# A change to a kernel

A Trainium2 kernel in raw Bass. Each change is traced through the code before it is run; then its result is given, and at the end why.

## The inputs

From the reference program:

~~~python
kernel_name = 'mk_xattn_seq_d2_seqx_r8_74cde1'
~~~

The reference program's inputs, by name, type and shape:

~~~text
x: float32 [16, 128, 256]
ctx_2048: float32 [16, 128, 256]
mask_1x1xSxS2_fc1: float32 [1, 1, 128, 128]
mask_Bx1xSxS2_ff1: float32 [16, 1, 128, 128]
L0_xattn_ln1_s: float32 [256]
L0_xattn_ln1_b: float32 [256]
L0_xattn_w_qkv: float32 [256, 768]
L0_xattn_b_qkv: float32 [768]
L0_xattn_w_ao: float32 [256, 256]
L0_xattn_b_ao: float32 [256]
L0_xattn_ln2_s: float32 [256]
L0_xattn_ln2_b: float32 [256]
L0_xattn_w_q: float32 [256, 256]
L0_xattn_b_q: float32 [256]
L0_xattn_w_kv: float32 [256, 512]
L0_xattn_b_kv: float32 [512]
L0_xattn_w_co: float32 [256, 256]
L0_xattn_b_co: float32 [256]
L0_xattn_ln3_s: float32 [256]
L0_xattn_ln3_b: float32 [256]
L0_xattn_w1: float32 [256, 1024]
L0_xattn_b1: float32 [1024]
L0_xattn_w2: float32 [1024, 256]
L0_xattn_b2: float32 [256]
L1_xattn_ln1_w: float32 [256]
L1_xattn_ln1_b: float32 [256]
L1_xattn_ln2_w: float32 [256]
L1_xattn_ln2_b: float32 [256]
L1_xattn_maa_x: float32 [256]
L1_xattn_maa_w1: float32 [256, 160]
L1_xattn_maa_w2: float32 [5, 32, 256]
L1_xattn_maa_stack: float32 [5, 256]
L1_xattn_time_decay: float32 [256]
L1_xattn_decay_w1: float32 [256, 64]
L1_xattn_decay_w2: float32 [64, 256]
L1_xattn_faaaa: float32 [32, 8]
L1_xattn_Wr: float32 [256, 256]
L1_xattn_Wk: float32 [256, 256]
L1_xattn_Wv: float32 [256, 256]
L1_xattn_Wg: float32 [256, 256]
L1_xattn_Wo: float32 [256, 256]
L1_xattn_gn_w: float32 [256]
L1_xattn_gn_b: float32 [256]
L1_xattn_ffn_maa_k: float32 [256]
L1_xattn_ffn_maa_r: float32 [256]
L1_xattn_ffn_Wk: float32 [256, 256]
L1_xattn_ffn_Wr: float32 [256, 256]
L1_xattn_ffn_Wv: float32 [256, 256]
~~~

## The kernel

This version passes the check below. Parts that the changes do not touch are left out, as marked.

~~~python
from contextlib import ExitStack
import numpy as np
import concourse.bass as bass
from concourse import mybir
F32 = mybir.dt.float32
I32 = mybir.dt.int32
ALU = mybir.AluOpType
ACT = mybir.ActivationFunctionType
AX_X = mybir.AxisListType.X
B, T, C = 16, 128, 256
P = 128
CT = C // P
NH, HD = 16, 16
RH, RS = 32, 8
F = 4 * C
FT = F // P
MIX, ME = 5, 32
# ... lines 18 to 20 left out
WEIGHTS = [("qkv", CT * 3 * C), ("ao", CT * C), ("q", CT * C), ("kv", CT * 2 * C), ("co", CT * C),
# ... lines 22 to 24 left out
W_AT, W_END = {}, 0
for _name, _n in WEIGHTS:
    W_AT[_name] = W_END
    W_END += _n
W_CUT1, W_CUT2 = W_AT["w1"], W_AT["o"]
COLS = [("ln1_s", 2), ("ln1_b", 2), ("bq0", 2), ("bk0", 2), ("ln2_s", 2), ("ln2_b", 2), ("bq1", 2), ("bk1", 2),
        ("ln3_s", 2), ("ln3_b", 2), ("b1", 8), ("r1_w", 2), ("r1_b", 2), ("maa_x", 2), ("stack", 10), ("td", 2),
        ("u", 2), ("r2_w", 2), ("r2_b", 2), ("fmk", 2), ("fmr", 2)]
C_AT, C_END = {}, 0
for _name, _n in COLS:
    C_AT[_name] = C_END
    C_END += _n
ROWS = ["bv0", "ao", "bv1", "co", "b2", "gn_w", "gn_b"]
K_ID, K_SEL, K_PAR, K_POW, K_END = 0, P, P + 32, P + 34, P + 35
DVE_ADDS = [(0, 1), (0, 3), (1, 3)]
POOL_ADDS = [(a, g) for a in range(2) for g in range(GRP) if (a, g) not in DVE_ADDS]
MIX_TURNS = [(1, 4), (0, 3), (2,)]
SP_ORDER = [
    ("b_wspread", 0, 3), ("d_store", 0, 5), ("b_vstore", 0, 3), ("a_load", 0, 0), ("b_vspread", 0, 3)]
PE_ORDER = [
# ... lines 45 to 51 stand in the diff
    ("a_prob_turn", (0, 0), 0), ("a_query", 1, 1), ("d_yturn", 0, 4), ("a_prob_turn", (0, 1), 0), ("a_scores", 1, 1),
    ("d_out", 0, 4), ("b_turn", 0, 2), ("a_prob_turn", (0, 2), 0), ("b_mlp1", 0, 2)]
DVE_ORDER = [
# ... lines 55 to 91 left out
def build(nc, x, enc, mask_self, mask_cross, weights, cols, rows, consts, out):
    spill = nc.dram_tensor("values_by_head", [2, CT, P, T], F32, kind="Internal").ap()
    with ExitStack() as ctx:
        def sb(name, shape):
            return ctx.enter_context(nc.sbuf_tensor(name, [P, *shape], F32))
# ... lines 97 to 103 left out
        W = sb("W", [W_END])
# ... lines 105 to 107 left out
        CST = sb("CST", [K_END])
        KB = sb("KB", [2, 2, CT])
        GNC = sb("GNC", [2, CT])
        A_ST, A_MV, A_RS = sb("A_ST", [6]), sb("A_MV", [2]), sb("A_RS", [1])
        A_N = sb("A_N", [C])
        A_LT = sb("A_LT", [CT, T])
        ENC = sb("ENC", [C])
        A_ET = sb("A_ET", [CT, T])
        QT = sb("QT", [CT, T])
# ... lines 117 to 125 left out
        B_LT = sb("B_LT", [CT, T])
        HG = sb("HG", [FT, T])
        XN, SX, XX = sb("XN", [CT, T + 1]), sb("SX", [CT, T]), sb("XX", [CT, T])
        MT = sb("MT", [CT, T])
# ... lines 130 to 135 stand in the diff
        V8, VC = sb("V8", [CT, RS, T]), sb("VC", [CT, T])
        G = sb("G", [C])
# ... lines 138 to 143 stand in the diff
        GM, GV, GE = sb("GM", [RH]), sb("GV", [RH]), sb("GE", [RH])
        GY, GT = sb("GY", [RH]), sb("GT", [RH])
        YA, YT = sb("YA", [CT, T]), sb("YT", [CT, T])
        D_ST, D_MV, D_RS = sb("D_ST", [6]), sb("D_MV", [2]), sb("D_RS", [1])
        D_N = sb("D_N", [C])
        XM, SM, XK, XR = sb("XM", [CT, T + 1]), sb("SM", [CT, T]), sb("XK", [CT, T]), sb("XR", [CT, T])
        RL, KK = sb("RL", [CT, T]), sb("KK", [CT, T])
        RR = sb("RR", [C])
        PS_S = pb("PS_S", [4, GH, T])
        PS_T = pb("PS_T", [512])
        PS_B = pb("PS_B", [2, 512])
        PS_D = pb("PS_D", [512])
        def sem(name):
            return ctx.enter_context(nc.semaphore(name))
# ... lines 158 to 164 left out
        a_ln = sem("a_ln")
# ... lines 166 to 197 left out
        b_ln = sem("b_ln")
# ... lines 199 to 207 left out
        b_mt = sem("b_mt")
        b_m2ps = sem("b_m2ps")
        b_mix = sem("b_mix")
# ... lines 211 to 229 left out
        d_rk = sem("d_rk")
        d_cps = sem("d_cps")
        d_ow = sem("d_ow")
        d_cv = sem("d_cv")
# ... lines 234 to 271 left out
        in_wb = sem("in_wb")
        in_mw = sem("in_mw")
        in_wd = sem("in_wd")
        set_col = sem("set_col")
        set_dve = sem("set_dve")
# ... lines 277 to 280 left out
        set_bo = sem("set_bo")
        set_rows = sem("set_rows")
# ... lines 283 to 288 stand in the diff
        hsel = CST[:, K_SEL:K_SEL + P // RS]
        hsel32 = CST[:, K_SEL:K_SEL + 32]
        BVT = HG[:, 0:2 * CT, :].rearrange("p (k t) n -> p k t n", t=CT)
        spread = PS_T[:, C:2 * C]
        turns, values, keys, queries = (PS_S[:, k].rearrange("p j n -> p (j n)")[:, 0:C] for k in range(4))
        def w(name, kt, n, lo, hi):
            at = W_AT[name] + kt * n
            return W[:, at + lo:at + hi]
        def col(name, k=0, n=1):
            return COL[:, C_AT[name] + k:C_AT[name] + k + n]
        def row(name):
            return ROW[:, ROWS.index(name), :]
        def over_tokens(ap, n, m=T):
            return ap.unsqueeze(2).to_broadcast([P, n, m])
        def over_heads(ap):
            return ap.unsqueeze(1).to_broadcast([P, GH, T])
        def heads(ap):
            return ap.rearrange("p (h d) -> p h d", d=RS)
        def tiles(ap):
            return ap.rearrange("p (t n) -> p t n", t=CT)
# ... lines 309 to 320 left out
        def later(b, a=0):
            return b > 0 or a > 0
# ... lines 323 to 326 left out
        def _(sp):
            sp.dma_start(X[:, 0, :], x[0]).then_inc(in_first, 16)
            sp.dma_start(CST[:, :], consts).then_inc(in_first, 16)
            sp.dma_start(CRAW[0:C_END, :], cols).then_inc(in_first, 16)
            sp.dma_start(W[:, 0:W_AT["ao"]], weights[:, 0:W_AT["ao"]]).then_inc(in_wq, 16)
            sp.dma_start(ROW[:, :, :], rows.unsqueeze(0).to_broadcast([P, len(ROWS), C])).then_inc(in_rows, 16)
            sp.dma_start(MASK[:, B, :], mask_self).then_inc(in_rows, 16)
            sp.dma_start(W[:, W_AT["ao"]:W_CUT1], weights[:, W_AT["ao"]:W_CUT1]).then_inc(in_wa, 16)
            sp.dma_start(ENC[:, :], enc[0]).then_inc(in_enc, 16)
# ... lines 336 to 345 stand in the diff
                    sp.dma_start(S0[:, :, t, :],
# ... lines 347 to 352 stand in the diff
            def b_vstore(b, _):
                sp.wait_ge(b_v, b + 1)
                sp.dma_start(spill[b % 2].rearrange("t p n -> p t n"), VC[:, :, :]).then_inc(b_vst, 16)
            def b_vspread(b, _):
                sp.wait_ge(b_vst, 16 * b + 16)
                sp.wait_ge(d_a, 2 * b)
                for t in range(CT):
                    src = spill[b % 2, t].rearrange("(h d) n -> h (d n)", d=RS).unsqueeze(1)
                    sp.dma_start(V8[:, t].rearrange("p d n -> p (d n)"), src.to_broadcast([P // RS, RS, RS * T]))\
                      .then_inc(b_v8, 16)
            def b_wspread(b, _):
                sp.wait_ge(b_ew, b + 1)
                sp.wait_ge(d_s, 2 * b)
                for t in range(CT):
                    sp.dma_start(W8[:, t], EW[:, t, :].unsqueeze(1).to_broadcast([P, RS, T])).then_inc(b_w8, 16)
            def a_load(b, _):
                if later(b):
                    sp.wait_ge(a_encps, b)
                    sp.dma_start(ENC[:, :], enc[b]).then_inc(in_enc, 16)
# ... lines 372 to 374 left out
            sp.wait_ge(stored, 16 * B)
        @block.tensor
        def _(pe):
            pe.wait_ge(in_first, IN_FIRST)
            pe.transpose(PS_D[:, 0:C_END], CRAW[0:C_END, :], CST[0:C_END, K_ID:K_ID + C_END]).then_inc(set_col, 1)
            def turn(dst, src):
                for t in range(CT):
                    last = pe.transpose(dst[:, t * P:(t + 1) * P], src[:, t * P:(t + 1) * P], ident)
                return last
            def to_channels(dst, name, n, lo, rhs, count=CT):
                for m in range(count):
                    for kt in range(CT):
                        last = pe.matmul(dst[:, m * T:(m + 1) * T], w(name, kt, n, lo + m * P, lo + (m + 1) * P),
                                         rhs[:, kt, 0:T], start=(kt == 0), stop=(kt == CT - 1))
                return last
            def to_tokens(dst, name, n, lo, lhs):
# ... lines 391 to 396 stand in the diff
                pe.wait_ge(a_masked, 4 * nr(b, 1) - 2)
                turn(values, ENC).then_inc(a_encps, 1)
            def a_turn(b, a):
                pe.wait_ge(a_nrm, nr(b, a) + 1)
                pe.wait_ge(a_masked, max(4 * nr(b, a) - 3, 0))
                turn(turns, A_N).then_inc(a_lnps, 1)
            def a_val(b, a):
                pe.wait_ge(a_masked, max(4 * nr(b, a) - 2, 0))
                if a:
                    if not later(b):
                        pe.wait_ge(in_wa, IN_WA)
                    pe.wait_ge(a_enc, b + 1)
                    to_tokens(values, "kv", 2 * C, C, A_ET).then_inc(a_vps, 1)
                else:
                    if not later(b):
                        pe.wait_ge(in_wq, IN_WQ)
                    pe.wait_ge(a_ln, nr(b, a) + 1)
                    to_tokens(values, "qkv", 3 * C, 2 * C, A_LT).then_inc(a_vps, 1)
            def a_key(b, a):
# ... lines 416 to 419 left out
                else:
                    if not later(b):
                        pe.wait_ge(in_wq, IN_WQ)
                    pe.wait_ge(a_ln, nr(b, a) + 1)
                    to_channels(keys, "qkv", 3 * C, C, A_LT).then_inc(a_kps, 1)
            def a_query(b, a):
                if not later(b, a):
                    pe.wait_ge(in_wq, IN_WQ)
# ... lines 428 to 433 stand in the diff
                    if not later(b):
                        pe.wait_ge(in_rows, IN_ROWS)
                        pe.wait_ge(set_dve, 2)
                        for k in range(2):
                            last = turn(PS_D[:, k * C:(k + 1) * C], row(f"bv{k}"))
                        last.then_inc(set_bv, 1)
            def a_scores(b, a):
# ... lines 441 to 443 left out
                for t in range(CT):
                    for g in range(GRP):
                        at = slice(32 * g, 32 * g + 32)
                        last = pe.matmul(PS_S[:, g, 2 * t:2 * t + 2, :], QT[at, t, :], KP[at, :, t, :],
# ... lines 448 to 450 left out
                if not later(b, a):
                    pe.wait_ge(in_wa, IN_WA)
# ... lines 453 to 458 stand in the diff
                if g == 0:
                    pe.wait_ge(a_res, nr(b, a))
# ... lines 461 to 475 left out
            def a_out(b, a):
                pe.wait_ge(a_ctx, nr(b, a) + 1)
                if not later(b, a):
                    pe.wait_ge(in_wa, IN_WA)
                to_tokens(PS_T[:, C:2 * C], "co" if a else "ao", C, 0, CTX).then_inc(a_ops, 1)
            def b_turn(b, k):
# ... lines 482 to 485 left out
                    pe.wait_ge(b_wd, b)
                turn(PS_B[:, 0, 0:C], B_N).then_inc(b_lnps, 1)
# ... lines 488 to 493 stand in the diff
            def b_mlp2(b, k):
                pe.wait_ge(b_hg, 2 * b + k + 1)
                for kt in range(k * FT // 2, (k + 1) * FT // 2):
                    last = pe.matmul(PS_B[:, 1, 0:C], HG[:, kt, :], w("w2", kt, C, 0, C),
                                     start=(kt == 0), stop=(kt == FT - 1))
                if k:
# ... lines 500 to 506 stand in the diff
                last.then_inc(b_m1ps, 1)
            def b_low2(b, n):
# ... lines 509 to 526 stand in the diff
                pe.wait_ge(b_mix, 3 * b + 2)
                if not later(b):
                    pe.wait_ge(set_wd1, 1)
                for kt in range(CT):
                    last = pe.matmul(PS_B[:, 1, 0:T], WD1[:, kt, :], MX[:, 1, kt, :],
                                     start=(kt == 0), stop=(kt == CT - 1))
                last.then_inc(b_d1ps, 1)
            def b_keyrec(b, k):
                if k:
                    to_channels(PS_B[:, 0, C:2 * C], "r", C, 0, MX[:, 3]).then_inc(b_krps, 1)
                else:
                    pe.wait_ge(b_mx, 3 * b + 2)
                    pe.wait_ge(b_mix, 3 * b + 3)
# ... lines 540 to 546 left out
            def b_valgate(b, k):
                if k:
                    to_channels(PS_B[:, 0, C:2 * C], "g", C, 0, MX[:, 4]).then_inc(b_vgps, 1)
# ... lines 550 to 553 left out
            def d_own(b, _):
                if not later(b):
                    pe.wait_ge(set_rows, 1)
                    for k, name in enumerate(("gn_w", "gn_b")):
                        last = turn(PS_D[:, k * C:(k + 1) * C], row(name))
                    last.then_inc(set_gn, 1)
                    pe.wait_ge(set_gnc, 1)
                pe.wait_ge(d_rk, b + 1)
                pe.wait_ge(b_v, b + 1)
                pe.wait_ge(d_f, b)
# ... lines 564 to 570 stand in the diff
                pe.wait_ge(d_cv, b + 1)
                pe.wait_ge(d_rs, 2 * b + 2)
                for t in range(CT):
                    for half in range(2):
                        at = 32 * (2 * t + half)
                        last = pe.matmul(PS_D[at:at + 32, :], hsel32,
# ... lines 577 to 584 left out
            def d_yturn(b, _):
                pe.wait_ge(d_n, b + 1)
                turn(PS_D[:, 0:C], O).then_inc(d_yps, 1)
            def d_out(b, _):
# ... lines 589 to 591 left out
                to_tokens(PS_D[:, 0:C], "o", C, 0, YT).then_inc(d_wops, 1)
            def d_turn(b, _):
                pe.wait_ge(d_nrm, b + 1)
                turn(PS_D[:, 0:C], D_N).then_inc(d_lnps, 1)
            def d_keyrec(b, k):
                pe.wait_ge(d_xkr, 2 * b + k + 1)
                if k:
                    to_tokens(PS_D[:, C:2 * C], "fr", C, 0, XR).then_inc(d_krps, 1)
                else:
                    to_channels(PS_D[:, 0:C], "fk", C, 0, XK)
            def d_val(b, _):
                pe.wait_ge(d_kk, b + 1)
                pe.wait_ge(d_rr, b + 1)
                if not later(b):
                    pe.wait_ge(set_fv, 1)
                to_tokens(PS_D[:, 0:C], "fv", C, 0, KK).then_inc(d_fps, 1)
            pieces = named(a_enc_turn, a_turn, a_val, a_key, a_query, a_scores, a_prob_turn, a_pv,
                           a_out,
                           b_turn, b_mlp1, b_mlp2, b_low1, b_low2, b_decay1, b_keyrec, b_decay2, b_valgate,
                           d_own, d_read, d_oturn, d_yturn, d_out, d_turn, d_keyrec, d_val)
            for i in range(B + LAG):
                run(pieces, PE_ORDER, i)
# ... lines 614 to 619 stand in the diff
            dve.wait_ge(in_first, IN_FIRST)
# ... lines 621 to 628 stand in the diff
            def moments(n, stat, var, ST, MV):
                dve.wait_ge(stat, n + 1)
                dve.bn_aggr(MV[:, :], ST[:, :]).then_inc(var, 1)
            def a_stats(b, a):
                if a:
                    dve.wait_ge(a_res, nr(b, 0) + 1)
                elif b == 1:
# ... lines 636 to 651 left out
            def d_normal(b, _):
                dve.wait_ge(d_rstd, b + 1)
                dve.wait_ge(d_lnps, b)
# ... lines 655 to 661 stand in the diff
                dve.wait_ge(a_score, 4 * nr(b, a) + g + 1)
                if not later(b, a) and g == 0:
                    dve.wait_ge(in_rows, IN_ROWS)
                if nr(b, a) > 1:
                    dve.wait_ge(a_turned, 4 * nr(b, a) + g - 7)
                if not later(b) and a and g == 0:
                    dve.wait_ge(in_rest, IN_REST)
                mask = MASK[:, b, :] if a else MASK[:, B, :]
                dve.tensor_tensor(SC[:, nr(b, a) % 2, g], PS_S[:, g], over_heads(mask), ALU.mult).then_inc(a_masked, 1)
                if not later(b, a) and g == 0:
# ... lines 672 to 696 left out
            def a_context(b, a):
                dve.wait_ge(a_rb, nr(b, a) + 1)
                dve.wait_ge(a_ops, nr(b, a))
                dve.tensor_tensor(CTX[:, :, :], tiles(PS_T[:, 0:C]), RB[:, :, :], ALU.mult).then_inc(a_ctx, 1)
            def a_sum(b, a):
                dve.wait_ge(a_ops, nr(b, a) + 1)
                dve.wait_ge(a_bias, nr(b, a) + 1)
                dve.tensor_tensor(X[:, b, :], PS_T[:, C:2 * C], X[:, b, :], ALU.add).then_inc(a_res, 1)
            def b_stats(b, k):
                if k:
                    dve.wait_ge(b_res, b + 1)
                else:
                    dve.wait_ge(a_res, nr(b, 1) + 1)
                dve.wait_ge(b_var, 2 * b + k)
                row_stats(b, b_stat, B_ST)
            def b_moments(b, k):
                dve.wait_ge(b_nrm, 2 * b + k)
                moments(2 * b + k, b_stat, b_var, B_ST, B_MV)
            def b_sum(b, _):
                dve.wait_ge(b_dnps, b + 1)
                dve.wait_ge(b_bias, b + 1)
                dve.tensor_tensor(X[:, b, :], PS_B[:, 1, 0:C], X[:, b, :], ALU.add).then_inc(b_res, 1)
            def b_mixed(b, _):
                dve.wait_ge(b_sx, b + 1)
                for t in range(CT):
                    last = dve.scalar_tensor_tensor(XX[:, t, :], SX[:, t, :], col("maa_x", t), XN[:, t, 1:T + 1],
# ... lines 723 to 735 stand in the diff
                dve.scalar_tensor_tensor(G[:, :], TG[:, :], 1.0, PS_B[:, 0, C:2 * C], ALU.add, ALU.mult)\
                    .then_inc(b_g, 1)
            def d_outer(b, t):
# ... lines 739 to 742 left out
                k = KR[:, 0, t, 0:T - 1].unsqueeze(1).to_broadcast([P, RS, T - 1])
                dve.tensor_tensor(AJ[:, t, :, 1:T], V8[:, t, :, 0:T - 1], k, ALU.mult).then_inc(d_a, 1)
            def d_scan(b, t):
# ... lines 746 to 749 left out
                dve.tensor_tensor_scan(SS[:, t].rearrange("p d n -> p (d n)"), W8[:, t].rearrange("p d n -> p (d n)"),
                                       AJ[:, t].rearrange("p d n -> p (d n)"), 0.0, ALU.mult, ALU.add)\
# ... lines 752 to 761 stand in the diff
                dve.tensor_tensor(SS[:, 0], SS[:, 0], r, ALU.mult).then_inc(d_rs, 1)
            def d_own(b, _):
                if not later(b):
                    dve.wait_ge(set_gn, 1)
# ... lines 766 to 777 stand in the diff
                o = PS_D[:, :].rearrange("p (j t e h) -> p t h e j", j=4, t=CT, e=2)
                for t in range(CT):
                    last = dve.tensor_tensor(O[:, t * P:(t + 1) * P].rearrange("p (h e j) -> p h e j", e=2, j=4),
                                             o[:, t, 0:P // RS],
                                             CV[:, t * P:(t + 1) * P].rearrange("p (h e j) -> p h e j", e=2, j=4),
                                             ALU.add)
                last.then_inc(d_o, 1)
            def d_means(b, _):
                dve.wait_ge(d_o, b + 1)
                dve.tensor_reduce(GM[:, :], heads(O[:, :]), AX_X, ALU.add).then_inc(d_m, 1)
            def d_centre(b, _):
                dve.wait_ge(d_m, b + 1)
                dve.scalar_tensor_tensor(heads(O[:, :]), over_tokens(GM[:, :], RH, RS), -1.0 / RS, heads(O[:, :]),
                                         ALU.mult, ALU.add).then_inc(d_cen, 1)
            def d_spread(b, _):
                dve.wait_ge(d_sq, b + 1)
                dve.tensor_reduce(GV[:, :], heads(OQ[:, :]), AX_X, ALU.add).then_inc(d_v, 1)
            def d_guess(b, step):
                if step == 0:
                    dve.wait_ge(d_v, b + 1)
                    dve.tensor_scalar(GE[:, :], GV[:, :], 1.0 / RS, EPS, ALU.mult, ALU.add).then_inc(d_gr, 1)
# ... lines 799 to 802 left out
                else:
                    dve.wait_ge(d_gr, 12 * b + 2)
                    dve.tensor_scalar(GY[:, :].bitcast(I32), GT[:, :].bitcast(I32), -1.0, float(0x5F3759DF),
                                      ALU.mult, ALU.add).then_inc(d_gr, 1)
            def d_newton(b, arg):
# ... lines 808 to 812 left out
                elif step == 1:
                    dve.tensor_tensor(GT[:, :], GT[:, :], GY[:, :], ALU.mult).then_inc(d_gr, 1)
# ... lines 815 to 823 left out
            def d_sum(b, _):
                dve.wait_ge(d_wops, b + 1)
                dve.tensor_tensor(X[:, b, :], PS_D[:, 0:C], X[:, b, :], ALU.add).then_inc(d_res, 1)
# ... lines 827 to 833 left out
            def d_mixed(b, k):
                dve.wait_ge(d_sx, b + 1)
                dst, name = ((XK, "fmk"), (XR, "fmr"))[k]
# ... lines 837 to 840 left out
            def d_mixing(b, _):
                dve.wait_ge(d_rr, b + 1)
                dve.wait_ge(d_fps, b + 1)
                dve.scalar_tensor_tensor(RR[:, :], RR[:, :], 1.0, PS_D[:, 0:C], ALU.add, ALU.mult).then_inc(d_f, 1)
# ... lines 845 to 852 left out
        def _(act):
            act.wait_ge(in_first, IN_FIRST)
            act.wait_ge(set_dve, 3)
            def turned(dst, src, s, bias):
                for t in range(CT):
                    last = act.activation(dst[:, t, :], src[:, t * T:(t + 1) * T], ACT.Identity,
                                          bias=col(bias, t), scale=col(s, t))
                return last
            def a_enc_copy(b, _):
                act.wait_ge(a_encps, b + 1)
                act.wait_ge(a_prev, b)
                if later(b):
                    act.wait_ge(a_vps, nr(b - 1, 1) + 1)
                    act.wait_ge(a_kps, nr(b - 1, 1) + 1)
# ... lines 867 to 873 stand in the diff
                v = values.rearrange("p (h q d) -> p h q d", q=2, d=HD)
                for q in range(2):
                    last = act.activation(VP[:, nr(b, a) % 2, :, q, q * HD:(q + 1) * HD], v[:, :, q, :], ACT.Copy)
                last.then_inc(a_v, 1)
            def a_key(b, arg):
                a, par = arg
                act.wait_ge(a_kps, nr(b, a) + 1)
                for t in range(CT):
                    last = act.activation(KP[:, par, t, :], keys[:, t * T:(t + 1) * T], ACT.Identity,
                                          bias=KB[:, a, par, t:t + 1], scale=CST[:, K_PAR + par:K_PAR + par + 1])
                last.then_inc(a_k, 1)
                if not later(b, a) and par:
# ... lines 886 to 891 stand in the diff
                if g == 0 and half == 0:
                    act.wait_ge(a_inv, max(nr(b, a) - 1, 0))
                for j in range(half * GH // 2, (half + 1) * GH // 2):
                    h, k = GH * g + j, NH // 2 * (j // 2) + 2 * g + j % 2
                    last = act.activation(SC[:, nr(b, a) % 2, g, j, :], SC[:, nr(b, a) % 2, g, j, :], ACT.Exp, bias=NMX[:, nr(b, a) % 2, h:h + 1],
# ... lines 897 to 899 left out
            def a_prob_copy(b, arg):
                a, g = arg
                act.wait_ge(a_turned, 4 * nr(b, a) + g + 1)
# ... lines 903 to 908 stand in the diff
                    .then_inc(a_wide, 1)
            def a_spread(b, a):
                act.wait_ge(a_pvps, nr(b, a) + 1)
                act.wait_ge(a_ctx, nr(b, a))
                act.activation(RB[:, :, :], tiles(spread), ACT.Copy).then_inc(a_rb, 1)
            def b_scale(b, k):
                act.wait_ge(b_lnps, 2 * b + k + 1)
                if k:
                    act.wait_ge(b_xx, b)
# ... lines 918 to 935 stand in the diff
            def b_keyrec(b, _):
                act.wait_ge(b_krps, b + 1)
                act.wait_ge(d_rs, 2 * b)
                act.wait_ge(d_rk, b)
                act.activation(KR[:, :, :, :].rearrange("p a t n -> p (a t n)"), PS_B[:, 0, :], ACT.Copy)\
                    .then_inc(b_kr, 1)
            def b_decay2(b, _):
                act.wait_ge(b_d2ps, b + 1)
                for t in range(CT):
                    last = act.activation(DW[:, t, :], PS_B[:, 1, t * T:t * T + T], ACT.Exp, bias=col("td", t))
                last.then_inc(b_wd, 1)
            def b_decays(b, _):
                act.wait_ge(b_wd, b + 1)
                act.wait_ge(b_w8, 32 * b)
                act.activation(EW[:, :, 1:T], DW[:, :, 0:T - 1], ACT.Exp, scale=-1.0).then_inc(b_ew, 1)
            def b_values(b, _):
# ... lines 952 to 954 left out
                act.activation(VC[:, :, :], tiles(PS_B[:, 0, 0:C]), ACT.Copy).then_inc(b_v, 1)
            def b_gatetanh(b, _):
                act.wait_ge(b_vgps, b + 1)
                act.wait_ge(b_g, b)
                act.activation(TG[:, :], PS_B[:, 0, C:2 * C], ACT.Tanh, scale=0.5).then_inc(b_tg, 1)
            def d_own(b, _):
                act.wait_ge(d_cps, b + 1)
                act.wait_ge(d_cv, b)
                act.activation(OW[:, :], PS_D[:, 0:RH], ACT.Copy).then_inc(d_ow, 1)
            def d_ocopy(b, _):
                act.wait_ge(d_ops, b + 1)
                act.activation(OH[:, :, :].rearrange("p j n -> p (j n)"), PS_D[:, :], ACT.Copy).then_inc(d_oh, 1)
# ... lines 967 to 972 left out
            def d_affine(b, _):
                act.wait_ge(d_yps, b + 1)
                act.wait_ge(d_yt, b)
                for t in range(CT):
                    last = act.activation(YA[:, t, :], PS_D[:, t * T:(t + 1) * T], ACT.Identity,
                                          bias=GNC[:, 1, t:t + 1], scale=GNC[:, 0, t:t + 1])
                last.then_inc(d_ya, 1)
            def d_scale(b, _):
                act.wait_ge(d_lnps, b + 1)
                act.wait_ge(d_xkr, 2 * b)
                turned(XM[:, :, 1:T + 1], PS_D[:, 0:C], "r2_w", "r2_b").then_inc(d_ln, 1)
            def d_keyrec(b, _):
                act.wait_ge(d_krps, b + 1)
                act.wait_ge(d_fin, b)
                act.activation(RL[:, :, :], tiles(PS_D[:, 0:C]), ACT.Relu).then_inc(d_relu, 1)
                act.activation(RR[:, :], PS_D[:, C:2 * C], ACT.Tanh, scale=0.5).then_inc(d_rr, 1)
# ... lines 989 to 994 left out
        def _(pool):
            pool.wait_ge(in_first, IN_FIRST)
            def inverse_root(n, eps, MV, RS_):
                pool.tensor_scalar(RS_[:, 0:1], MV[:, 1:2], 1.0, EPS, ALU.mult, ALU.add).then_inc(eps, 1)
# ... lines 999 to 1003 left out
            def a_addbias(b, a):
# ... lines 1005 to 1007 left out
                pool.tensor_tensor(X[:, b, :], X[:, b, :], row("co" if a else "ao"), ALU.add).then_inc(a_bias, 1)
# ... lines 1009 to 1019 left out
            def a_addmask(b, arg):
# ... lines 1021 to 1032 left out
                if a:
                    pool.tensor_tensor(SC[:, nr(b, a) % 2, g], SC[:, nr(b, a) % 2, g], over_heads(MADD[:, b % 2, :]), ALU.add).then_inc(a_added, 1)
                else:
                    pool.tensor_tensor(SC[:, nr(b, a) % 2, g], SC[:, nr(b, a) % 2, g], over_heads(MADD[:, 2, :]), ALU.add).then_inc(a_added, 1)
            def b_root(b, k):
                pool.wait_ge(b_var, 2 * b + k + 1)
# ... lines 1039 to 1044 stand in the diff
            def b_addbias(b, _):
                pool.wait_ge(b_nrm, 2 * b + 1)
                pool.tensor_tensor(X[:, b, :], X[:, b, :], row("b2"), ALU.add).then_inc(b_bias, 1)
# ... lines 1048 to 1050 left out
            def b_shift(b, _):
                pool.wait_ge(b_first, b + 1)
                pool.wait_ge(b_ln, 2 * b + 2)
                pool.wait_ge(b_mix, 3 * b)
                pool.tensor_tensor(SX[:, :, :], XN[:, :, 0:T], XN[:, :, 1:T + 1], ALU.subtract).then_inc(b_sx, 1)
# ... lines 1056 to 1060 left out
            def b_addnorm(b, n):
                pool.wait_ge(b_mix, 3 * b + n + 1)
# ... lines 1063 to 1065 left out
            def d_first_states(b, _):
# ... lines 1067 to 1069 left out
                pool.tensor_copy(AJ[:, :, :, 0:1], S0[:, b, :, :].unsqueeze(3)).then_inc(d_s0, 1)
            def d_rstate(b, _):
                pool.wait_ge(d_s, 2 * b + 2)
                r = KR[:, 1, 1, :].unsqueeze(1).to_broadcast([P, RS, T])
                pool.tensor_tensor(SS[:, 1], SS[:, 1], r, ALU.mult).then_inc(d_rs, 1)
# ... lines 1075 to 1081 left out
            def d_before(b, _):
                if not later(b):
                    pool.wait_ge(in_wd, IN_WD)
                    fv = W[:, W_AT["fv"]:W_AT["fv"] + CT * C]
                    pool.tensor_scalar(fv, fv, 0.5, 0.0, ALU.mult, ALU.add).then_inc(set_fv, 1)
                pool.wait_ge(d_sx, b)
                pool.tensor_copy(XM[:, :, 0:1], PREV[:, b, :, 0:1]).then_inc(d_first, 1)
            def d_final(b, _):
                pool.wait_ge(d_f, b + 1)
                pool.tensor_tensor(X[:, b, :], RR[:, :], X[:, b, :], ALU.add).then_inc(d_fin, 1)
# ... lines 1092 to 1095 left out
def kernel(**inputs):
# ... lines 1097 to 1106 left out
    def padded(m, shape, at=0):
# ... lines 1108 to 1119 left out
    weights = np.concatenate([parts[name] for name, _ in WEIGHTS], axis=1)
# ... lines 1121 to 1126 left out
    cols = np.concatenate([vectors[name].reshape(-1, P) for name, _ in COLS], axis=0)
# ... lines 1128 to 1149 left out
~~~

## The check

Each version is built for the chip and then run in the instruction-level simulator with its race detector on. The run must end, and the outputs must be finite and agree with the reference within bounds. A version can fail by a data race, a semaphore race, a deadlock, NaN or inf, wrong values, a read of memory that it has not written, or a refusal by the build. The simulator fills memory that was never written with NaN and refuses most reads of bytes that still belong to an earlier tile. The race detector takes semaphore waits and drains, with what follows from them, as order. Queue order serves between TensorE's matmuls and transposes, except in the row-tile case below; on another engine it does not order a compute instruction's write after an earlier compute instruction's read, whatever the distance. It also counts as data races, when nothing orders them, two engines on one PSUM bank and 32-partition quadrant, reads included; two matmuls from different row tiles of one tiling mode into one bank and quadrant; and two Pool instructions in which different Q7 cores both read or both write the same 16 partitions, the cores being counted from each operand's start partition. A wait on an engine's compute instruction covers its earlier compute instructions. Most reads of SBUF or PSUM bytes last written under another tensor's name are refused, padding included.

## Change 1, to the kernel above

~~~diff
--- before.py
+++ after.py
@@ -45,7 +45,7 @@
     ("a_turn", 0, 0), ("b_mlp1", 1, 3), ("a_prob_turn", (0, 3), 1), ("b_mlp2", 0, 3), ("d_turn", 0, 5),
     ("a_val", 0, 0), ("b_mlp2", 1, 3), ("a_pv", 0, 1), ("a_key", 0, 0), ("d_keyrec", 0, 5), ("a_query", 0, 0),
     ("b_turn", 1, 3), ("a_out", 0, 1), ("d_keyrec", 1, 5), ("a_prob_turn", (1, 0), 2), ("a_scores", 0, 0),
-    ("b_low1", 0, 3), ("d_val", 0, 5), ("a_prob_turn", (1, 1), 2), ("b_low2", 0, 3), ("a_prob_turn", (1, 2), 2),
+    ("b_low1", 0, 3), ("d_val", 0, 5), ("a_prob_turn", (1, 1), 2), ("b_low2", 0, 3), ("b_low2", 1, 3), ("a_prob_turn", (1, 2), 2),
     ("d_own", 0, 4), ("a_enc_turn", 0, 1), ("a_prob_turn", (1, 3), 2), ("b_low2", 2, 3), ("d_read", 0, 4),
     ("a_pv", 1, 2), ("b_decay1", 0, 3), ("d_oturn", 0, 4), ("b_decay2", 0, 3), ("a_val", 1, 1), ("b_keyrec", 0, 3),
     ("a_key", 1, 1), ("b_keyrec", 1, 3), ("a_out", 1, 2), ("a_turn", 1, 1), ("b_valgate", 0, 3), ("b_valgate", 1, 3),
@@ -130,6 +130,7 @@
         MX = sb("MX", [MIX, CT, T])
         DT, DW, EW = sb("DT", [T]), sb("DW", [CT, T]), sb("EW", [CT, T])
         WD1, MW = sb("WD1", [CT, P]), sb("MW", [C])
+        ONE = sb("ONE", [1])
         TG = sb("TG", [C])
         W8 = sb("W8", [CT, RS, T])
         KR = sb("KR", [2, CT, T])
@@ -138,6 +139,8 @@
         AJ = sb("AJ", [CT, RS, T])
         SS = sb("SS", [CT, RS, T])
         RK = sb("RK", [CT, T])
+        USEL = sb("USEL", [CT, P // RS])
+        QB, HB = sb("QB", [CT]), sb("HB", [FT])
         O, OQ = sb("O", [C]), sb("OQ", [C])
         OH = sb("OH", [GH, T])
         CV, OW = sb("CV", [C]), sb("OW", [RH])
@@ -283,6 +286,14 @@
         set_gn = sem("set_gn")
         set_gnc = sem("set_gnc")
         set_self = sem("set_self")
+        set_maa = sem("set_maa")
+        set_moved = sem("set_moved")
+        set_qps = sem("set_qps")
+        set_qb = sem("set_qb")
+        set_qw = sem("set_qw")
+        set_hps = sem("set_hps")
+        set_hb = sem("set_hb")
+        set_hw = sem("set_hw")
         stored = sem("stored")
         IN_FIRST, IN_WQ, IN_ROWS, IN_WA, IN_REST, IN_STATES, IN_WB, IN_WD = (16 * n for n in (3, 1, 2, 1, 2, 2, 1, 1))
         ident = CST[:, K_ID:K_ID + P]
@@ -336,10 +347,13 @@
             sp.dma_start(MASK[:, 0:B, :], mask_cross.rearrange("b q k -> q b k")).then_inc(in_rest, 16)
             sp.dma_start(X[:, 1:B, :], x[1:B].rearrange("b s c -> s b c")).then_inc(in_rest, 16)
             sp.dma_start(W[:, W_CUT1:W_CUT2], weights[:, W_CUT1:W_CUT2]).then_inc(in_wb, 16)
-            for k, i in enumerate((3, 4)):
-                sp.dma_start(MW[k * ME:(k + 1) * ME, :],
-                             weights[i * ME % P:i * ME % P + ME, W_AT["maa2"] + i * C:W_AT["maa2"] + (i + 1) * C])\
-                  .then_inc(in_mw, 16)
+            def stack_row(i):
+                at = C_AT["stack"] + CT * i
+                return cols[at:at + CT, :].rearrange("t p -> (t p)").unsqueeze(0)
+            sp.wait_ge(set_dve, 1)
+            at = W_AT["maa2"] + 3 * C
+            sp.dma_start(MW[ME:2 * ME, :], weights[3 * ME:4 * ME, at:at + C]).then_inc(in_mw, 16)
+            sp.dma_start(MW[3 * ME:3 * ME + 1, :], stack_row(3)).then_inc(in_mw, 16)
             flat = enc[:, 2:2 + RS, :].rearrange("b s c -> b (s c)")
             with nc.allow_non_contiguous_dma(reason="32-byte pieces of the first states"):
                 for t in range(CT):
@@ -347,6 +361,10 @@
                                  flat[:, t * P * RS:(t + 1) * P * RS].rearrange("b (p d) -> p b d", d=RS))\
                       .then_inc(in_states, 16)
             sp.dma_start(W[:, W_CUT2:W_END], weights[:, W_CUT2:W_END]).then_inc(in_wd, 16)
+            sp.wait_ge(in_wb, IN_WB)
+            for i in (0, 1, 2, 4):
+                at = W_AT["maa2"] + i * C
+                sp.dma_start(W[3 * ME:3 * ME + 1, at:at + C], stack_row(i)).then_inc(in_mw, 16)
             def d_store(b, _):
                 sp.wait_ge(d_fin, b + 1)
                 sp.dma_start(out[b], X[:, b, :]).then_inc(stored, 16)
@@ -391,6 +409,12 @@
                 for kt in range(CT):
                     last = pe.matmul(dst, lhs[:, kt, 0:T], w(name, kt, n, lo, lo + C),
                                      start=(kt == 0), stop=(kt == CT - 1))
+                return last
+            def to_column(dst, name, n, shift):
+                for m in range(n // P):
+                    for kt in range(CT):
+                        last = pe.matmul(dst[:, m:m + 1], w(name, kt, n, m * P, (m + 1) * P), col(shift, kt),
+                                         start=(kt == 0), stop=(kt == CT - 1))
                 return last
             def a_enc_turn(b, _):
                 pe.wait_ge(in_enc, 16 * b + 16)
@@ -428,6 +452,8 @@
                 pe.wait_ge(a_ln, nr(b, a) + 1)
                 pe.wait_ge(a_masked, 4 * nr(b, a))
                 if a:
+                    if not later(b):
+                        pe.wait_ge(set_qw, 1)
                     to_channels(queries, "q", C, 0, A_LT).then_inc(a_qps, 1)
                 else:
                     to_channels(queries, "qkv", 3 * C, 0, A_LT).then_inc(a_qps, 1)
@@ -453,6 +479,10 @@
                     pe.wait_ge(set_bvt, 1)
                     to_tokens(PS_D[:, 0:C], "ao", C, 0, BVT[:, 0])
                     to_tokens(PS_D[:, C:2 * C], "co", C, 0, BVT[:, 1]).then_inc(set_bo, 1)
+                    to_column(PS_B[:, 0, 0:CT], "q", C, "ln2_b").then_inc(set_qps, 1)
+                if not later(b) and a:
+                    pe.wait_ge(in_wb, IN_WB)
+                    to_column(PS_B[:, 1, 0:FT], "w1", F, "ln3_b").then_inc(set_hps, 1)
             def a_prob_turn(b, arg):
                 a, g = arg
                 pe.wait_ge(a_exp, 4 * nr(b, a) + g + 1)
@@ -488,6 +518,7 @@
             def b_mlp1(b, k):
                 if not later(b, k):
                     pe.wait_ge(in_wb, IN_WB)
+                    pe.wait_ge(set_hw, 1)
                 if k == 0:
                     pe.wait_ge(b_ln, 2 * b + 1)
                 to_channels(PS_B[:, 1 - k, :], "w1", F, k * (F // 2), B_LT, FT // 2).then_inc(b_up, 1)
@@ -500,7 +531,9 @@
                     last.then_inc(b_dnps, 1)
             def b_low1(b, _):
                 pe.wait_ge(b_xx, b + 1)
-                for m, lo in enumerate((0, 3 * ME)):
+                if not later(b):
+                    pe.wait_ge(set_maa, 1)
+                for m, lo in enumerate((0, P)):
                     for kt in range(CT):
                         last = pe.matmul(PS_B[:, 1, m * T:(m + 1) * T], w("maa1", kt, C, lo, lo + P), XX[:, kt, :],
                                          start=(kt == 0), stop=(kt == CT - 1))
@@ -509,18 +542,14 @@
                 if n == 0:
                     pe.wait_ge(b_mt, b + 1)
                     if not later(b):
-                        pe.wait_ge(in_mw, 32)
-                    for t in range(CT):
-                        for m in range(CT):
-                            for bank, at in ((0, ME), (1, 0)):
-                                by = MW[:, m * P:(m + 1) * P] if t else w("maa2", 1 - bank, C, m * P, (m + 1) * P)
-                                last = pe.matmul(PS_B[:, bank, t * C + m * T:t * C + (m + 1) * T], by[at:at + ME],
-                                                 MT[at:at + ME, t, :], start=True, stop=True)
-                else:
+                        pe.wait_ge(in_mw, 16 * MIX + 16)
+                elif n == 2:
                     pe.wait_ge(b_mix, 3 * b + 1)
+                for k, i in enumerate(MIX_TURNS[n]):
+                    by = MW[:, :] if i == 3 else w("maa2", i, C, 0, C)
                     for m in range(CT):
-                        last = pe.matmul(PS_B[:, 0, m * T:(m + 1) * T], w("maa2", 2, C, m * P, (m + 1) * P), MT[:, 0, :],
-                                         start=True, stop=True)
+                        last = pe.matmul(PS_B[:, n % 2, k * C + m * T:k * C + (m + 1) * T], by[:, m * P:(m + 1) * P],
+                                         MT[:, i // 3, :], start=True, stop=True)
                 last.then_inc(b_m2ps, 1)
             def b_decay1(b, _):
                 pe.wait_ge(b_mx, 3 * b + 1)
@@ -564,7 +593,7 @@
                 for t in range(CT):
                     pe.transpose(PS_D[:, C + t * P:C + (t + 1) * P], VC[:, t, :], ident)
                 for t in range(CT):
-                    last = pe.matmul(PS_D[:, t * (P // RS):(t + 1) * (P // RS)], RK[:, t, :], hsel,
+                    last = pe.matmul(PS_D[:, t * (P // RS):(t + 1) * (P // RS)], RK[:, t, :], USEL[:, t, :],
                                      start=True, stop=True)
                 last.then_inc(d_cps, 1)
             def d_read(b, _):
@@ -614,6 +643,9 @@
         @block.vector
         def _(dve):
             dve.memset(VP[:, :, :, :, :], 0.0)
+            dve.memset(MW[:, :], 0.0)
+            dve.memset(ONE[:, :], 0.0)
+            dve.memset(ONE[3 * ME:3 * ME + 1, :], 30.0)
             dve.memset(EW[:, :, 0:1], 0.0).then_inc(set_dve, 1)
             dve.wait_ge(set_col, 1)
             dve.tensor_copy(COL[:, :], PS_D[:, 0:C_END]).then_inc(set_dve, 1)
@@ -621,8 +653,10 @@
             dve.wait_ge(set_dve, 2)
             for a in range(2):
                 for par in range(2):
-                    last = dve.tensor_scalar(KB[:, a, par, :], col(f"bk{a}", 0, 2), CST[:, K_PAR + par:K_PAR + par + 1],
-                                             None, ALU.mult)
+                    dve.tensor_scalar(KB[:, a, par, :], col(f"bk{a}", 0, 2), CST[:, K_PAR + par:K_PAR + par + 1],
+                                      None, ALU.mult)
+            for t in range(CT):
+                last = dve.tensor_scalar(USEL[:, t, :], hsel, col("u", t), None, ALU.mult)
             last.then_inc(set_dve, 1)
             def row_stats(b, stat, ST):
                 dve.bn_stats(ST[:, :], X[:, b, :]).then_inc(stat, 1)
@@ -655,7 +689,14 @@
                 normalise(b, D_MV, D_RS, D_N).then_inc(d_nrm, 1)
             def a_query(b, a):
                 dve.wait_ge(a_qps, nr(b, a) + 1)
-                dve.tensor_tensor(QT[:, :, :], tiles(queries), over_tokens(col(f"bq{a}", 0, 2), CT), ALU.add)\
+                if a and not later(b):
+                    dve.wait_ge(set_qps, 1)
+                    dve.tensor_tensor(QB[:, :], PS_B[:, 0, 0:CT], col("bq1", 0, CT), ALU.add).then_inc(set_qb, 1)
+                    dve.wait_ge(set_qb, 1)
+                    dve.wait_ge(set_hps, 1)
+                    dve.tensor_tensor(HB[:, :], PS_B[:, 1, 0:FT], col("b1", 0, FT), ALU.add).then_inc(set_hb, 1)
+                bias = QB[:, :] if a else col("bq0", 0, CT)
+                dve.tensor_tensor(QT[:, :, :], tiles(queries), over_tokens(bias, CT), ALU.add)\
                     .then_inc(a_q, 1)
             def a_mask(b, arg):
                 a, g = arg
@@ -723,13 +764,12 @@
                                                     ALU.mult, ALU.add)
                 last.then_inc(b_xx, 1)
             def b_streams(b, n):
-                dve.wait_ge(b_m2ps, 2 * b + (2 if n == 2 else 1))
-                for k, i in enumerate(MIX_TURNS[n]):
-                    for t in range(CT):
-                        at = k * C + t * T
-                        last = dve.scalar_tensor_tensor(MX[:, i, t, :], PS_B[:, n % 2, at:at + T], col("stack", 2 * i + t),
-                                                        SX[:, t, :], ALU.add, ALU.mult)
-                last.then_inc(b_mix, 1)
+                dve.wait_ge(b_m2ps, 3 * b + n + 1)
+                i, k = MIX_TURNS[n][0], len(MIX_TURNS[n])
+                dve.tensor_tensor(MX[:, i:i + 3 * k - 2:3].rearrange("p k t n -> p k (t n)"),
+                                  PS_B[:, n % 2, 0:k * C].rearrange("p (k n) -> p k n", n=C),
+                                  SX[:, :, :].rearrange("p t n -> p (t n)").unsqueeze(1).to_broadcast([P, k, C]),
+                                  ALU.mult).then_inc(b_mix, 1)
             def b_gate(b, _):
                 dve.wait_ge(b_tg, b + 1)
                 dve.wait_ge(d_yt, b)
@@ -752,10 +792,7 @@
                     .then_inc(d_s, 1)
             def d_ruk(b, _):
                 dve.wait_ge(b_kr, b + 1)
-                for k in range(CT):
-                    last = dve.scalar_tensor_tensor(RK[:, k, :], KR[:, 1, k, :], col("u", k), KR[:, 0, k, :],
-                                                    ALU.mult, ALU.mult)
-                last.then_inc(d_rk, 1)
+                dve.tensor_tensor(RK[:, :, :], KR[:, 1], KR[:, 0], ALU.mult).then_inc(d_rk, 1)
             def d_rstate(b, _):
                 dve.wait_ge(d_s, 2 * b + 1)
                 r = KR[:, 1, 0, :].unsqueeze(1).to_broadcast([P, RS, T])
@@ -766,12 +803,8 @@
                     dve.tensor_copy(GNC[:, :, :].rearrange("p k t -> p (k t)"),
                                     PS_D[:, :].rearrange("p (k n) -> p k n", n=T)[:, :, 0]).then_inc(set_gnc, 1)
                 dve.wait_ge(d_ow, b + 1)
-                n = P // RS
-                for t in range(CT):
-                    last = dve.tensor_tensor(heads(CV[:, t * P:(t + 1) * P]),
-                                             heads(PS_D[:, C + t * P:C + (t + 1) * P]),
-                                             over_tokens(OW[:, t * n:(t + 1) * n], n, RS), ALU.mult)
-                last.then_inc(d_cv, 1)
+                dve.tensor_tensor(heads(CV[:, :]), heads(PS_D[:, C:2 * C]), over_tokens(OW[:, :], RH, RS), ALU.mult)\
+                    .then_inc(d_cv, 1)
             def d_output(b, _):
                 dve.wait_ge(d_otps, b + 1)
                 dve.wait_ge(d_yps, b)
@@ -867,7 +900,10 @@
                 act.activation(A_ET[:, :, :], tiles(values), ACT.Copy).then_inc(a_enc, 1)
             def a_scale(b, a):
                 act.wait_ge(a_lnps, nr(b, a) + 1)
-                turned(A_LT, turns, f"ln{a + 1}_s", f"ln{a + 1}_b").then_inc(a_ln, 1)
+                if a:
+                    act.activation(A_LT[:, :, :], tiles(turns), ACT.Copy).then_inc(a_ln, 1)
+                else:
+                    turned(A_LT, turns, "ln1_s", "ln1_b").then_inc(a_ln, 1)
             def a_val(b, a):
                 act.wait_ge(a_vps, nr(b, a) + 1)
                 act.wait_ge(a_pvps, max(nr(b, a) - 1, 0))
@@ -886,6 +922,11 @@
                     act.wait_ge(set_bv, 1)
                     act.activation(BVT[:, :, :, :].rearrange("p k t n -> p (k t n)"), PS_D[:, :], ACT.Copy)\
                         .then_inc(set_bvt, 1)
+                if not later(b) and a and par:
+                    act.wait_ge(set_hps, 1)
+                    for t in range(CT):
+                        last = act.activation(w("w1", t, F, 0, F), w("w1", t, F, 0, F), ACT.Copy, scale=col("ln3_s", t))
+                    last.then_inc(set_hw, 1)
             def a_exps(b, arg):
                 a, g, half = arg
                 act.wait_ge(a_max, 4 * nr(b, a) + g + 1)
@@ -903,6 +944,11 @@
                 act.activation(PT[:, g], PS_T[:, :].rearrange("p (j n) -> p j n", n=T), ACT.Copy)\
                     .then_inc(a_pt, 1)
             def a_widen(b, a):
+                if not later(b, a):
+                    act.wait_ge(set_qps, 1)
+                    for t in range(CT):
+                        last = act.activation(w("q", t, C, 0, C), w("q", t, C, 0, C), ACT.Copy, scale=col("ln2_s", t))
+                    last.then_inc(set_qw, 1)
                 act.wait_ge(a_inv, nr(b, a) + 1)
                 act.wait_ge(a_pvps, nr(b, a))
                 act.activation(RW[:, :].rearrange("p (h d) -> p h d", d=HD), over_tokens(RINV[:, nr(b, a) % 2], NH, HD), ACT.Copy)\
@@ -918,18 +964,20 @@
                     act.wait_ge(b_mx, 3 * b)
                     turned(XN[:, :, 1:T + 1], PS_B[:, 0], "r1_w", "r1_b").then_inc(b_ln, 1)
                 else:
-                    turned(B_LT, PS_B[:, 0], "ln3_s", "ln3_b").then_inc(b_ln, 1)
+                    act.activation(B_LT[:, :, :], tiles(PS_B[:, 0, 0:C]), ACT.Copy).then_inc(b_ln, 1)
             def b_gelu(b, k):
                 act.wait_ge(b_up, 2 * b + k + 1)
                 act.wait_ge(b_dnps, b)
+                if not later(b, k):
+                    act.wait_ge(set_hb, 1)
                 for m in range(FT // 2):
                     at = k * FT // 2 + m
                     last = act.activation(HG[:, at, :], PS_B[:, 1 - k, m * T:(m + 1) * T], ACT.Gelu_apprx_tanh,
-                                          bias=col("b1", at))
+                                          bias=HB[:, at:at + 1])
                 last.then_inc(b_hg, 1)
             def b_low(b, _):
                 act.wait_ge(b_m1ps, b + 1)
-                act.activation(MT[:, :, :], tiles(PS_B[:, 1, 0:C]), ACT.Tanh).then_inc(b_mt, 1)
+                act.activation(MT[:, :, :], tiles(PS_B[:, 1, 0:C]), ACT.Tanh, bias=ONE[:, 0:1]).then_inc(b_mt, 1)
             def b_decay1(b, _):
                 act.wait_ge(b_d1ps, b + 1)
                 act.activation(DT[:, :], PS_B[:, 1, 0:T], ACT.Tanh).then_inc(b_dt, 1)
@@ -1039,6 +1087,10 @@
                 inverse_root(2 * b + k, b_eps, B_MV, B_RS).then_inc(b_rstd, 1)
                 if not later(b, k):
                     pool.wait_ge(in_wb, IN_WB)
+                    maa1 = W[:, W_AT["maa1"]:W_AT["maa1"] + CT * C].rearrange("p (k e) -> p k e", e=C)
+                    pool.tensor_copy(maa1[:, :, 5 * ME:6 * ME], maa1[:, :, 3 * ME:4 * ME]).then_inc(set_moved, 1)
+                    pool.wait_ge(set_moved, 1)
+                    pool.memset(maa1[:, :, 3 * ME:4 * ME], 0.0).then_inc(set_maa, 1)
                     pool.memset(WD1[:, :, DE:P], 0.0)
                     dec1 = W[:, W_AT["dec1"]:W_AT["dec1"] + CT * DE].rearrange("p (k e) -> p k e", e=DE)
                     pool.tensor_copy(WD1[:, :, 0:DE], dec1).then_inc(set_wd1, 1)
~~~

### Trace

1. Hunks in order.
   - PE_ORDER gains `("b_low2", 1, 3)`.
   - New SBUF: ONE, USEL, QB, HB. Eight new set_ semaphores.
   - SP: MW is filled at rows 32:64 and row 96, after `set_dve` 1. Four stack rows go into W row 96 after `in_wb`.
   - PE: `to_column`; `set_qw` in a_query; two `to_column` calls after the scores (PS_B banks 0 and 1); `set_hw` in b_mlp1; b_low1 from columns 0 and 128; b_low2 in three turns; USEL in d_own.
   - DVE: memsets of MW and ONE, USEL, QB and HB in a_query, b_streams, d_ruk and CV as single instructions.
   - ACT: plain copies in a_scale and b_scale, scaling of w1 and q, HB and ONE as biases.
   - Pool: columns of maa1 moved, then zeroed.

2. b_low2 counts. Each call does `last.then_inc(b_m2ps, 1)`, three per b, and b_streams waits `3 * b + n + 1`. For b=0 that is 1, 2, 3; for b=7, 22, 23, 24; for b=15, 46, 47, 48. The counts match. Turn 0 writes bank 0 with i=1 and 4, turn 1 bank 1 with i=0 and 3, turn 2 bank 0 with i=2. The slices `i:i+3*k-2:3` give 1:5:3, 0:4:3 and 2:3:3, the same sets. Turn 2 is held by `b_mix, 3 * b + 1`, and b_decay1 on bank 1 by `3 * b + 2`. While DVE reads bank 0, PE writes bank 1, so the banks differ. Closed.

3. Is the low-rank arithmetic intact? Columns 96:128 of maa1 move to 160:192 and are then zeroed. The second half (128:256) has i=4 on rows 0:32 and i=3 on rows 32:64. MW holds block 3 on rows 32:64, and `MT[:, i // 3, :]` picks half 1 for i=3 and 4. With bias 30 at row 96 the tanh is 1, so row 96 of each `by` block adds the stack vector. That replaces `col("stack", ...)`. The padding of maa1 and maa2 lies in left-out lines of `kernel`. The printed use of `lo + P` up to column 224 and of full-height maa2 block 2 fits zero padding.

4. `in_mw` needs 16*5+16 = 96. Two MW transfers give 32 and four stack rows 64, so 96 is the full total. The stack rows follow `sp.wait_ge(in_wb, IN_WB)`, so they land after the weights under them. The MW transfers follow `set_dve` 1, which covers the earlier MW memset. Closed.

5. ONE: `dve.memset(ONE[:, :], 0.0)` is followed by `dve.memset(ONE[3 * ME:3 * ME + 1, :], 30.0)` with no wait, both writing partition 96 on one engine. Could that count as a race? The stated rules name a write after an earlier read on such an engine; two writes in queue order are not named. The Trainium skill's Vector engine page says the next held op starts after the pipe drains, yet denies that this gap is a fence for a read after a write; about two writes it does not say. This remains a possible fault, not a certain one. Readers of ONE on ACT wait `set_dve` 3, which is enough.

6. USEL is written after DVE's wait on `set_dve` 2, so COL is ready. PE's d_own waits `d_rk`, a later DVE instruction. Moving u from RK into the selector keeps the sum over channels. CV: [128, 32, 8] on all operands, with OW in the same 32 head columns. Closed.

7. Pool: the copy reads 96:128, `set_moved` is waited for, then the memset runs. b_low1 waits `set_maa`. The write after the read is ordered. Closed.

8. Query bias. `to_column(PS_B[:, 0, 0:CT], "q", ...)` runs in a_scores(0,0), under `if not later(b, a)`, after that call's scores. ACT a_widen(0,0) waits `set_qps` and scales q, and PE a_query(0,1) waits `set_qw`. DVE a_query(0,1) waits `set_qps`. Could this loop? Everything needed for it belongs to a=0, and DVE's a_query(0,0) uses `col("bq0", 0, CT)` with none of the new waits. It closes.

9. MLP bias: who raises `set_hps`? Only `to_column(PS_B[:, 1, 0:FT], "w1", F, "ln3_b").then_inc(set_hps, 1)`, under `if not later(b) and a`. These lines stand between the body of a_scores and `def a_prob_turn`; the `pieces` list also has a_prob_turn straight after a_scores. So it happens only in a_scores(0,1), after the score matmuls in that function.

10. What do those matmuls need? They read `QT[at, t, :]`. For (0,1), QT is written by DVE a_query(0,1), which ends `.then_inc(a_q, 1)`. The three opening lines of a_scores are left out, so the exact wait is not visible. A version that passes must order the read of QT after its write by DVE, and a_q is the increment attached to that write. For (0,1) that takes the third increment.

11. What does DVE do before that increment? In a_query(0,1): `dve.wait_ge(set_qps, 1)`, the QB add, `dve.wait_ge(set_qb, 1)`, then `dve.wait_ge(set_hps, 1)`, the HB add, and only then the add into QT. DVE therefore stays at `set_hps` >= 1 with a_q at 2. PE's scores in a_scores(0,1) need that add, with the `to_column` that raises `set_hps` behind them on its own in-order queue. Each waits for the other.

12. Can anything break the cycle? `set_hps` has no other increment in the diff and is a new name, so no left-out old line raises it. An earlier a_scores call has a=0, and a later one has b>0 or is behind (0,1). PE cannot pass its wait: engines sync only through semaphores and run their own streams. If PE somehow did not wait for QT, the scores would read unordered data, which the passing version cannot do. The cycle holds on every schedule.

13. ACT's wait on `set_hps` follows `last.then_inc(a_k, 1)` in a_key, so the keys are already published. It is stuck as well. b_mlp1 on `set_hw` and b_gelu on `set_hb` come later and add no earlier fault.

14. Weighing. The certain fault is the cycle between DVE a_query(0,1) and PE a_scores(0,1): PE needs QT, QT waits for `set_hps`, and `set_hps` is issued after the scores. The unwaited pair of ONE memsets is the only other doubt, and the given rules do not plainly forbid it. The forecast is a deadlock in the first cross-attention of batch 0.

Verdict before the run: it deadlocks (chance of passing: 4 in 100).

### Result

The version failed with a data race.

~~~text
RaceCondition: Single-core race (core 0)
WRITE(ONE) without proper synchronization with prior op WRITE(ONE) which is DVE instruction #3, but this WRITE is only synchronized with DVE instructions through #0.
Prior Instruction I-4821 : DVE Memset out=[dt.float32@ONE_set:[[1, 128], [1, 1]]] mode=Const constant=0 
Current Instruction I-4822 : DVE Memset out=[dt.float32@ONE_set+96:[[1, 1], [1, 1]]] mode=Const constant=1106247680 
~~~

## Trying a fix

Step 5 named the fault: `I-4822` fills partition 96 of `ONE` unordered after `I-4821`, DVE #3, being synchronized only through #0. The existing `set_dve` 2 wait supplies the order. Steps 9 to 12 found the deadlock behind it, so `set_hps` must be raised in a_scores(0,0).

~~~diff
--- before.py
+++ after.py
@@ -481,5 +481,4 @@
                     to_tokens(PS_D[:, C:2 * C], "co", C, 0, BVT[:, 1]).then_inc(set_bo, 1)
                     to_column(PS_B[:, 0, 0:CT], "q", C, "ln2_b").then_inc(set_qps, 1)
-                if not later(b) and a:
                     pe.wait_ge(in_wb, IN_WB)
                     to_column(PS_B[:, 1, 0:FT], "w1", F, "ln3_b").then_inc(set_hps, 1)
@@ -646,5 +645,4 @@
             dve.memset(MW[:, :], 0.0)
             dve.memset(ONE[:, :], 0.0)
-            dve.memset(ONE[3 * ME:3 * ME + 1, :], 30.0)
             dve.memset(EW[:, :, 0:1], 0.0).then_inc(set_dve, 1)
             dve.wait_ge(set_col, 1)
@@ -652,4 +650,5 @@
             dve.wait_ge(in_first, IN_FIRST)
             dve.wait_ge(set_dve, 2)
+            dve.memset(ONE[3 * ME:3 * ME + 1, :], 30.0)
             for a in range(2):
                 for par in range(2):
~~~

The wait for `set_dve` 2 covers the zero fill, and the third increment publishes the 30.0 to ACT. With its `if` gone, the `w1` product follows the `q` product in a_scores(0,0), before anything waits for `set_hps`. `in_wb` comes from a transfer that SP issues unconditionally, and PS_B is unused that early. No count or space changes. The padding of `maa1` and `maa2` and the left-out orders remain the risk; a pass is likely. Chance of passing: 84 in 100.

The patched version passed the check.

The pass confirms the patched version; no hunk ran alone, and it was not run on a chip. It cures the race. That steps 9 to 12 found a deadlock rests on the left-out wait of a_scores and was not run. "must be raised in a_scores(0,0)" is too strong: raising it at another place ahead of those scores in PE's queue, such as PE's `a_val(0,1)`, could also open that cycle. PE now waits for `in_wb` sooner.

## Why change 1 failed

By the check, queue order alone serves between two compute instructions of one engine only for TensorE's matmuls and transposes, the row-tile case apart. Before, no `ONE` existed and the printed setup memsets wrote separate tensors. For the likely hang: an increment queued behind a wait that needs it never comes.

For the chip, the Trainium skill's Vector engine page models an output starting in another quadrant than the last as held; by that model the order holds and only the checker objects.

The trace in hindsight. Step 5 went wrong. It quoted the right pair, then concluded "This remains a possible fault, not a certain one", because the check names a write after an earlier read. The same passage counts semaphore waits and drains as order and lets queue order serve between TensorE instructions, so two overlapping writes on DVE with no wait were decided on the page. Step 5 also named the held op, but did not work out from the held rule that the second memset is one.

Step 14 therefore ranked wrongly. The memsets stand at the head of the DVE stream, long before `a_query`, so the race is met first even if the cycle is real.

Steps 9 to 12 describe a likely second fault. The failing run stopped earlier, so the hang was not run. The patched version does not have it: `to_column` for `set_hps` now runs in a_scores(0,0), while the `HB` add stays in `a_query`.

To carry over. When a change initialises a buffer with a full memset and then overwrites part of it on the same engine, TensorE apart, look for a semaphore wait or a drain that orders the two, or make the ranges disjoint. Rank such a pair by its place in the stream before a later deadlock.
